# A change to a kernel

A Trainium2 kernel in raw Bass. Each change is traced through the code before it is run; then its result is given, and at the end why.

## The inputs

From the reference program:

~~~python
kernel_name = 'mk_sandwich_d1_jaxref_r4_401f01'
_drawn_inputs = setup_inputs
def setup_inputs(seed: int=0):
    np.random.seed(seed)
    _w = jnp.asarray
    def _L0_attn_setup():
        import jax, jax.numpy as jnp
        import numpy as np
        EMBED_DIM = 256
        NUM_HEADS = 16
        HEAD_DIM = EMBED_DIM // NUM_HEADS
        BATCH = 2
        SEQ = 512
        key = jax.random.key(seed)
        ks = jax.random.split(key, 9)
        f16 = jnp.float16
        def w(k):
            return (jax.random.normal(k, (EMBED_DIM, EMBED_DIM), dtype=jnp.float32) * 0.02).astype(f16)
        def b(k):
            return (jax.random.normal(k, (EMBED_DIM,), dtype=jnp.float32) * 0.02).astype(f16)
        hidden = (jax.random.normal(ks[0], (BATCH, SEQ, EMBED_DIM), dtype=jnp.float32) * 0.5).astype(f16)
        return {'hidden_states': hidden, 'wq': w(ks[1]), 'bq': b(ks[2]), 'wk': w(ks[3]), 'bk': b(ks[4]), 'wv': w(ks[5]), 'bv': b(ks[6]), 'wo': w(ks[7]), 'bo': b(ks[8])}
    _L0_attn_in = _L0_attn_setup()
    def _L0_ffn_setup():
        import jax, jax.numpy as jnp
        import numpy as np
        D, F, E, K = (256, 688, 8, 2)
        key = jax.random.key(seed)
        k0, k1, k2, k3, k4 = jax.random.split(key, 5)
        s = 0.02
        x = jax.random.normal(k0, (2, 128, D), jnp.float32)
        Ws = jax.random.normal(k1, (D, E), jnp.float32) * s
        bs = jnp.zeros((E,), jnp.float32)
        Wg = jax.random.normal(k2, (E, D, F), jnp.float32) * s
        Wu = jax.random.normal(k3, (E, D, F), jnp.float32) * s
        Wd = jax.random.normal(k4, (E, F, D), jnp.float32) * s
        return {'x': x, 'Ws': Ws, 'bs': bs, 'Wg': Wg, 'Wu': Wu, 'Wd': Wd}
    _L0_ffn_in = _L0_ffn_setup()
    _d = {'L0_attn_hidden_states': _L0_attn_in['hidden_states'], 'L0_attn_wq': _L0_attn_in['wq'], 'L0_attn_bq': _L0_attn_in['bq'], 'L0_attn_wk': _L0_attn_in['wk'], 'L0_attn_bk': _L0_attn_in['bk'], 'L0_attn_wv': _L0_attn_in['wv'], 'L0_attn_bv': _L0_attn_in['bv'], 'L0_attn_wo': _L0_attn_in['wo'], 'L0_attn_bo': _L0_attn_in['bo'], 'L0_ffn_Ws': _L0_ffn_in['Ws'], 'L0_ffn_bs': _L0_ffn_in['bs'], 'L0_ffn_Wg': _L0_ffn_in['Wg'], 'L0_ffn_Wu': _L0_ffn_in['Wu'], 'L0_ffn_Wd': _L0_ffn_in['Wd']}
    _x0 = _d['L0_attn_hidden_states']
    _d['L0_attn_hidden_states'] = jax.random.normal(jax.random.fold_in(jax.random.key(seed), 1), (8, 512, 256), dtype=_x0.dtype)
    del _x0
    return _d
def setup_inputs(seed=0):
    import zlib
    import numpy as np
    out = dict(_drawn_inputs(seed))
    spreads = {'L0_ffn_bs': (0.0, 0.1)}
    factors = {}
    for name, (base, spread) in spreads.items():
        noise = np.random.default_rng([zlib.crc32(name.encode()), seed]).standard_normal(out[name].shape)
        drawn = base * np.exp(spread * noise) if base else spread * noise
        out[name] = jnp.asarray(drawn.astype(out[name].dtype))
    for name, factor in factors.items():
        out[name] = (out[name] * factor).astype(out[name].dtype)
    return out
~~~

## The kernel

This version passes the check below. Parts that the changes do not touch are left out, as marked.

~~~python
from contextlib import ExitStack
import concourse.bass as bass
from concourse import mybir
ALU = mybir.AluOpType
ACT = mybir.ActivationFunctionType
AX = mybir.AxisListType
F32 = mybir.dt.float32
F16 = mybir.dt.float16
BF16 = mybir.dt.bfloat16
U32 = mybir.dt.uint32
P = 128
B, T, D = 8, 512, 256
H, HD = 16, 16
KD = D // P
QT = T // P
G, J = 4, 4
NT = B * QT
E, F = 8, 688
FC = -(-F // P)
FR = F - (FC - 1) * P
TILES_OF = ((0,), (1, 3), (2,))
FILLS = [(j, tiles) for tiles in TILES_OF for j in range(J)]
S_FILLS = [((j + J // 2) % J, tiles) for tiles in ((2, 0), (1,), (3,)) for j in range(J)]
CUTS = len(TILES_OF)
NF = len(FILLS)
def width(key_tiles):
    return sum(T - P * kt for kt in key_tiles)
P_COL = {(kt, j): sum(width(tiles) for _, tiles in FILLS[:i]) + width(tiles[:m])
         for i, (j, tiles) in enumerate(FILLS) for m, kt in enumerate(tiles)}
P_COLS = sum(width(tiles) for _, tiles in FILLS)
TOP = 2
TS = 2 * P
REGION = B * T + TS
TILES = (TOP * B * T + E * (TS - 1)) // TS
SPARE_TILES = TILES - TOP * B * T // TS
ROWS = E * REGION + (SPARE_TILES + 1) * TS
RESULTS = B * T + (E + SPARE_TILES + 1) * TS
W = D + 4
FIRST_TILE = 4 * G + 2
# ... lines 40 to 45 stand in the diff
GU_UP = (FC - 1) * P
GU_LAST = 2 * GU_UP
GU = GU_LAST + P // 2 + FR
UP_ROWS = GU - GU_LAST
PV_LAG = 7
LN_EPS = 1e-5
LN_EPS16 = 2.0 ** -24 * 168
# ... lines 53 to 61 left out
        self.eng, self.sem, self.spare, self.base, self.n = eng, sem, spare, 0, 0
# ... lines 63 to 73 left out
def build(nc, x, wq, wk, wv, wo, bq, bk, bv, bo, ws, bs, wg, wu, wd, out):
# ... lines 75 to 78 left out
    with outer:
        def sb(stack, name, shape, dt):
            return stack.enter_context(nc.sbuf_tensor(name, shape, dt))
        def sem(name):
            return outer.enter_context(nc.semaphore(name))
        spare = sem("spare")
        bank = [outer.enter_context(nc.psum_tensor(f"bank{i}", [P, 512], F32)) for i in range(8)]
        keep = {
            "ident": sb(outer, "ident", [P, P], F16),
            "gu": [sb(outer, f"gu_part{i}", [P, E * KD * GU], F16) for i in range(2)],
            "wd": [sb(outer, f"wd_part{i}", [P, E * FC * D], F16) for i in range(2)],
            "slot": sb(outer, "slot", [P, QT, TOP], U32),
            "rows": sb(outer, "rows", [P, QT, TOP, W // 2], F32),
# ... lines 92 to 102 left out
        attention(nc, sb, sem, spare, bank, keep, x, wq, wk, wv, wo, bq, bk, bv, bo, ws, bs, wg, wu, wd,
# ... lines 104 to 113 left out
def scatter_rows(gp, keep, xs_dram, part, parts):
    n = TOP * QT
    for i in range(part * n // parts, (part + 1) * n // parts):
# ... lines 117 to 121 left out
def attention(nc, sb, sem, spare, bank, keep, x, wq, wk, wv, wo, bq, bk, bv, bo, ws, bs, wg, wu, wd,
# ... lines 123 to 127 left out
    with stack:
# ... lines 129 to 142 left out
        mask = sb(stack, "mask", [P, T], F16)
        before = sb(stack, "before", [P, P], F16)
# ... lines 145 to 147 left out
        tile_xT = [sb(stack, f"tile_xT{j}", [P, KD, TS], F16) for j in range(2)]
# ... lines 149 to 171 left out
        xnT = sb(stack, "xnT", [P, KD, T], F16)
        qT = sb(stack, "qT", [P, G, T], F16)
        kT = sb(stack, "kT", [P, G, T], F16)
        va = sb(stack, "va", [P, G, QT, J, HD + 1], F16)
        v16 = sb(stack, "v16", [P, QT, J * HD], F16)
        nmax = sb(stack, "nmax", [P, 2, QT, P], F16)
        pT = sb(stack, "pT", [P, P_COLS], F16)
        gap_y = qT[:, 0:2, :].rearrange("p g t -> p (g t)").bitcast(F32).rearrange("p (t d) -> p t d", d=D)
# ... lines 180 to 191 left out
        unused = sb(stack, "unused", [P, 2, T], F16)
        rden = sb(stack, "rden", [P, QT, J], F32)
        att = sb(stack, "att", [P, QT, D], F16)
        attT = sb(stack, "attT", [P, KD, T], F16)
# ... lines 196 to 205 left out
        h1, h2 = [stage[1][:, :].bitcast(F16)[:, part * FC * D:(part + 1) * FC * D].rearrange("p (c n) -> p c n", c=CP)
                  for part in range(2)]
# ... lines 208 to 215 left out
        den = sb(stack, "den", [P, QT], F32)
        wts = sb(stack, "wts", [P, QT, TOP], F32)
        row = sb(stack, "row", [P, QT, E], F32)
        prow = [sb(stack, f"prow{r}", [P, QT, E], F32) for r in range(TOP)]
        slotf = sb(stack, "slotf", [P, QT, TOP], F32)
        rows16 = keep["rows"][:, :, :, :].bitcast(F16)
# ... lines 222 to 227 stand in the diff
        M16, C16 = M_BANK[:, :].bitcast(F16), C_BANK[:, :].bitcast(F16)
        TILE_XT16 = PV_BANK[:, 0:KD * TS // 2].bitcast(F16)
        spares = pT[:, 0:(SPARE_TILES + 1) * (TS // P) * W].rearrange("p (e t w) -> p e t w", t=TS // P, w=W)
        OUT = PV_BANK[:, :].rearrange("p (t j c) -> p t j c", t=QT, j=J)
        LOGITS_OF = [bank_[:, 0:QT * E].rearrange("p (t e) -> p t e", t=QT) for bank_ in (K_BANK, C_BANK)]
        RANKS_OF = [bank_[:, 64:64 + QT * E].rearrange("p (t e) -> p t e", t=QT) for bank_ in (K_BANK, C_BANK)]
# ... lines 234 to 277 left out
        s_mm = sem("s_mm")
        s_max = sem("s_max")
        st_mm = sem("st_mm")
# ... lines 281 to 288 left out
        e1_ready = sem("e1_ready")
        slot_ready = sem("slot_ready")
        cut_ready = sem("cut_ready")
        ids_ready = sem("ids_ready")
        spare_ready = sem("spare_ready")
        copy_ready = sem("copy_ready")
        zeros_out = sem("zeros_out")
# ... lines 296 to 301 stand in the diff
        lo_ready = sem("lo_ready")
        LAST = G * B - 1
        EARLY_AT = ({"q": (1, 2), "k": (3, 4), "v": (5,), "max": (6, 7), "attT": (7, 8), "xnT": (10, 11)},
                    {"q": (1, 2), "k": (3, 4), "v": (5,), "max": (6, 7), "y0": (0,), "y1": (2,)},
                    {"q": (1, 2), "k": (3, 4), "v": (5,), "max": (6, 7), "xn2T": (11,)},
                    {"q": (1, 2), "k": (3, 4), "v": (5,), "max": (6, 7), "logits": (1,), "ranks": (8,)})
        TILE_AT = ({"q": (1,), "k": (3,), "v": (5,), "max": (7,), "attT": (9,), "xnT": (11,)},
# ... lines 309 to 316 left out
        def evicted_at(grp, what):
            if grp >= FIRST_TILE:
                at = grp * NF + steps(grp, what)[-1]
                return at + 1 if what == "v" else at
            return grp * NF + {"q": 3, "k": 5, "v": 7, "max": 8, "attT": 9, "xnT": 11, "y0": 1, "y1": 3, "xn2T": 12}[what]
# ... lines 322 to 338 left out
        FIRST_PLAN = 3
        NB = CP + 1
        def gap_block(m, n):
            gate_bank, up_bank = S_BANK[(CP * m + min(n, CP - 1)) % 2], ST_BANK[(CP * m + min(n, CP - 1)) % 2]
            if n < CP - 1:
                return slice(0, P), n, slice(0, 2 * TS), gate_bank[:, :], up_bank[:, :]
            if n == CP - 1:
                return slice(0, P), n, slice(0, TS), gate_bank[:, 0:TS], gate_bank[:, TS:2 * TS]
            both = up_bank[:, 0:TS]
            return slice(0, FR), CP - 1, slice(TS, 2 * TS), both[0:FR, :], both[P // 2:P // 2 + FR, :]
# ... lines 349 to 353 left out
        AT_NEXT_NORM = ((0, 0), (0, 1), (0, 1), (0, 5), (0, 6))
# ... lines 355 to 362 left out
        def uses_of():
            use, count = {}, [0, 0, 0]
            def add(what, of, home):
                use[what, of] = (home, count[home])
# ... lines 367 to 372 left out
            for grp in range(G * B):
                for i in range(NF):
# ... lines 375 to 377 left out
            early = tuple(count)
# ... lines 379 to 387 left out
        def wait_taken(eng, key):
            home, n = USE[key]
            eng.wait_ge(TAKEN[home], n + 1)
        def filled(key):
            return FILLED[USE[key][0]]
        def taken(key):
            return TAKEN[USE[key][0]]
        def misc(key):
# ... lines 396 to 403 stand in the diff
                return stage[n % 2][:, :]
            return stage[n % 2][:, 0:KD * F]
        def landed(n):
            return sum(16 * (4 if m % 3 == 1 else 1) for m in range(n % 2, n + 1, 2))
        def places(n, part):
            e, which = n // 3, n % 3
            if which == 1:
                return ((keep["wd"][part][:, e * (FC * D):(e + 1) * (FC * D)], stage_of(n)),)
            dst = keep["gu"][part][:, e * (KD * GU):(e + 1) * (KD * GU)].rearrange("p (k c) -> p k c", k=KD)
# ... lines 413 to 416 left out
        with nc.Block() as block:
            @block.sync
            def _(sp):
                def load_x(dst, b, signal):
                    sp.dma_start(dst[:, :, :], x_v[b, :, :, :]).then_inc(signal, 16)
                def load_piece(n):
                    e, which, signal = n // 3, n % 3, piece_in[n % 2]
                    if n >= 2:
                        sp.wait_ge(lo_ready, n - 1)
                    if which == 1:
                        st = stage[n % 2]
                        sp.dma_start(st[:, 0:(FC - 1) * D].rearrange("p (c d) -> p c d", c=FC - 1),
                                     wd[e, 0:(FC - 1) * P, :].rearrange("(c p) d -> p c d", p=P)).then_inc(signal, 16)
                        for at, rows in ((0, FR), (FR, P // 2 - FR), (P // 2, FR)):
                            sp.dma_start(st[at:at + rows, (FC - 1) * D:FC * D],
                                         wd[e, (FC - 1) * P:(FC - 1) * P + rows, :]).then_inc(signal, 16)
                    else:
                        sp.dma_start(stage_of(n).rearrange("p (k f) -> p k f", k=KD),
                                     (wg, None, wu)[which][e, :, :].rearrange("(k p) f -> p k f", p=P)
                                     ).then_inc(signal, 16)
# ... lines 437 to 444 left out
                    row = sp.value_load(table[0:1, 0, n:n + 1], min_val=0, max_val=ROWS - TS)
                    sp.dma_start(xin[:, :, :], xs_dram[bass.ds(row, TS), :].rearrange("(t p) d -> p t d", p=P)
                                 ).then_inc(tile_in, 16)
                def tile_behind(grp):
                    n = grp + 2 - FIRST_TILE
                    if 0 <= n < EARLY_TILES:
                        load_tile(n)
# ... lines 452 to 464 stand in the diff
                        sp.wait_ge(x1_ready, b)
                        sp.dma_start(x1_v[b - 1, :, :, :], x1[:, :, :]).then_inc(x1_out, 16)
                    load_x(xr_sb, b, xr_in)
                    tile_behind(G * b + 2)
                    tile_behind(G * b + 3)
                    pieces(4, 2 * G)
# ... lines 471 to 484 left out
                load_piece(0)
                sp.wait_ge(zero_ready, 1)
                load_piece(1)
# ... lines 488 to 492 left out
                for n in range(2, EARLY + 2):
                    load_piece(n)
# ... lines 495 to 517 left out
            def _(pool):
# ... lines 519 to 525 left out
                ch.link(gp.iota(spare_ids[:, :, :], [[TS, SPARE_TILES + 1], [1, TS // P]],
                                base=B * T + E * TS, channel_multiplier=TS // P, **any_f))
# ... lines 528 to 538 left out
                for part in keep["gu"]:
                    ch.link(gp.memset(part[:, :].rearrange("p (r c) -> p r c", c=GU)[:, :, GU_LAST + FR:GU_LAST + P // 2],
# ... lines 541 to 548 left out
                diagonal = mask[:, T - P:T]
# ... lines 550 to 569 left out
                def cut(grp, c):
                    pool.wait_ge(p_ready, NF * grp + J * (c + 1) + 2)
                    tiles = TILES_OF[c]
                    at = P_COL[tiles[0], 0]
                    banks = pT[:, at:at + J * width(tiles)].rearrange("p (j n) -> p j n", j=J)
                    for kt in tiles:
                        at = P_COL[kt, 0] - P_COL[tiles[0], 0]
                        diagonal = banks[:, :, at:at + P]
                        last = gp.affine_select(out=diagonal, in_=diagonal, compare_op=ALU.is_ge, fill=0.0, base=0,
                                                pattern=[[0, J], [1, P]], channel_multiplier=-1)
# ... lines 580 to 588 left out
                def tile_low(n, m):
                    pool.wait_ge(h1_ready, 4 * n + m + 1)
                    cols = slice(0, 2 * TS) if m < CP - 1 else slice(0, TS)
# ... lines 592 to 605 left out
                def batch(b):
                    first, in_last, scattering = b == 0, b == B - 1, b >= 2
                    for g in range(G):
                        for c in range(CUTS):
                            at = (g, c)
                            if at == (0, 0) and not in_last:
                                rsqrt(1 if first else 3 * b - 1)
# ... lines 613 to 620 left out
                            if at == (1, 1) and not first:
                                rsqrt(3 * b - (1 if in_last else 0))
                            if at == (2, 0) and not first:
                                rsqrt(3 * b + 1 - (1 if in_last else 0))
                            if c < len(PIECES_AT[b, g]):
                                low_part(PIECES_AT[b, g][c])
# ... lines 627 to 632 left out
                for n in range(EARLY):
# ... lines 634 to 654 left out
                gp.iota(pad_ids, [[TS, E], [1, TS // P]], base=B * T, channel_multiplier=TS // P, **any_f
# ... lines 656 to 668 left out
            def _(act):
# ... lines 670 to 676 left out
                def evict(what, of):
                    key = (what, of)
                    if what == "y0" and of:
                        act.wait_ge(x1_out, 16 * of + 16)
                        act.wait_ge(xn2_ready, of)
# ... lines 682 to 686 left out
                    elif what == "q":
                        last = sc.activation(qT[:, of % G, :], misc(key)[:, :], ACT.Identity,
                                             bias=bq_sb[:, of % G:of % G + 1])
                    elif what == "k":
                        last = sc.activation(kT[:, of % G, :], misc(key)[:, :], ACT.Identity,
                                             bias=bk_sb[:, of % G:of % G + 1])
                    elif what == "v":
                        if of:
                            act.wait_ge(v_out, of)
                        last = sc.activation(v16[:, :, :].rearrange("p t c -> p (t c)"), misc(key)[:, 0:QT * J * HD], ACT.Copy)
                    elif what == "max":
                        last = sc.activation(qT[:, of % G, :], misc(key)[:, :], ACT.Copy)
                    else:
                        half = int(what[1])
# ... lines 701 to 707 stand in the diff
                    last.then_inc(hi_ready, 1)
                def scale_stage(n):
                    act.wait_ge(hi_ready, n + 1)
                    sc.activation(stage_of(n), stage_of(n), ACT.Copy, scale=WSCALE).then_inc(scaled_ready, 1)
                def copy_rows(b):
                    act.wait_ge(xn2_ready, b + 1)
                    sc.activation(rows16[:, :, 1, 0:D], xn2, ACT.Copy).then_inc(copy_ready, 1)
                def take_tile_xT(n):
# ... lines 716 to 720 left out
                    sc.activation(tile_xT[n % 2][:, :, :], TILE_XT16.rearrange("p (k t) -> p k t", k=KD), ACT.Copy
                                  ).then_inc(tile_xT_out, 1)
                def tanh(n, c):
                    rows, cols = slice(0, P if c < FC - 1 else FR), slice(TS * (c % 2), TS * (c % 2) + TS)
                    act.wait_ge(up_mm, FC * n + c + 1)
                    if n == 0 and c == 0:
                        act.wait_ge(lo_ready, PIECES)
# ... lines 728 to 733 left out
                def tile_high(n, part):
                    if n == 0 and part == 0:
                        act.wait_ge(rows_cleared, 1)
                    act.wait_ge(hid_ready, FC * n + (2, 4, 5, 6)[part])
                    if n:
                        act.wait_ge(down_mm, CP * (n - 1) + min(part, CP - 1) + 1)
                    rows, m, cols = ((slice(0, P), 0, slice(0, 2 * TS)), (slice(0, P), 1, slice(0, 2 * TS)),
                                     (slice(0, P), 2, slice(0, TS)), (slice(0, FR), 2, slice(TS, 2 * TS)))[part]
# ... lines 742 to 761 left out
                def batch(b, first, in_last):
                    for g in range(G):
                        grp = G * b + g
                        for i, (j, tiles) in enumerate(FILLS):
                            lo, hi = P_COL[tiles[0], j], P_COL[tiles[0], j] + width(tiles)
                            act.wait_ge(st_mm, NF * grp + i + 1)
                            act.wait_ge(pv_mm, NF * grp + i + 1)
                            sc.activation(pT[:, lo:hi], ST_BANK[i % 2][:, 0:hi - lo], ACT.Exp,
                                          scale=1.0 / INV_SCALE).then_inc(p_ready, 1)
                            n = grp - FIRST_TILE
                            if n >= 1 and i == 0:
                                tile_high(n - 1, 3)
                            if n >= 0 and i in (4, 8, 10):
                                tile_high(n, (4, 8, 10).index(i))
                            if n >= 0 and i in AT_UP:
# ... lines 777 to 782 stand in the diff
                                take_tile_xT(n + 1)
                            if (g, i) == (3, 2) and not first:
                                copy_rows(b - 1)
                            if (g, i) == (3, 5) and not first:
                                weight(b - 1)
                            if i in (3, 7) and i // 4 < len(PIECES_AT[b, g]):
                                high_part(PIECES_AT[b, g][i // 4])
                            if i in (4, 8) and i // 4 <= len(PIECES_AT[b, g]):
                                scale_stage(PIECES_AT[b, g][i // 4 - 1])
                evict("xnT", 0)
                for g in range(G - 1):
# ... lines 794 to 799 stand in the diff
                evict("max", 0)
                for n in range(2, EARLY):
                    high_part(n)
                    scale_stage(n)
                act.wait_ge(zeros_out, 16)
                for b in range(B):
                    batch(b, b == 0, b == B - 1)
# ... lines 807 to 849 left out
            def _(dve):
# ... lines 851 to 860 left out
                v.memset(nmax[:, 1, :, :], 0.0).then_inc(pv_mm, NF)
# ... lines 862 to 880 left out
                def bias_v(grp):
# ... lines 882 to 884 left out
                    bias = bv_sb[:, 64 * g:64 * (g + 1)].rearrange("p (j d) -> p j d", j=J)
                    v.tensor_tensor(va[:, g, :, :, 0:HD], v16[:, :, :].rearrange("p t (j d) -> p t j d", j=J),
                                    bias.unsqueeze(1).broadcast_to([P, QT, J, HD]), ALU.add).then_inc(v_out, 1)
                def maxima(grp, g, i):
                    j, tiles = S_FILLS[i]
                    at = 0
                    dve.wait_ge(s_mm, NF * grp + i + 1)
                    for qt in tiles:
                        n = P * (qt + 1)
                        last = v.tensor_tensor_reduce(
                            out=unused[:, i % 2, at:at + n], in0=S_BANK[i % 2][:, at:at + n], in1=mask[:, T - n:T],
                            scale=-1.0, scalar=3.0e38, op0=ALU.add, op1=ALU.min,
                            accum_out=nmax[:, g % 2, qt, 32 * j + HD:32 * j + HD + 1])
                        at += n
                    last.then_inc(s_max, 1)
                def take_att(grp, g):
                    dve.wait_ge(pv_mm, NF * (grp + 2))
                    o = PV_BANK[:, :].rearrange("p (t j c) -> p t j c", t=QT, j=J)
                    ch.link(v.reciprocal(rden[:, :, :], o[:, :, :, HD]))
                    v.tensor_tensor(att[:, :, 64 * g:64 * (g + 1)].rearrange("p t (j d) -> p t j d", j=J), o[:, :, :, 0:HD],
                                    rden[:, :, :].unsqueeze(3).broadcast_to([P, QT, J, HD]), ALU.mult).then_inc(att_out, 1)
# ... lines 906 to 973 left out
                def slots(b, at):
# ... lines 975 to 994 left out
                    elif at == 3:
                        ch.settle()
                        v.tensor_copy(slot[:, :, :], slotf[:, :, :])
                        v.tensor_copy(keep["rows"][:, :, :, :].bitcast(U32)[:, :, :, D // 2], ids[:, :, :])
                        v.tensor_copy(keep["rows"][:, :, :, D // 2 + 1], wts[:, :, :]
                                      ).then_inc(slot_ready, 1)
                        ch.mark(v.tensor_scalar(ids[:, :, :], ids[:, :, :], float(T), None, ALU.add))
                def next_norm(b, n, at, first=False):
                    if at in (0, 1):
                        if at == 0:
                            dve.wait_ge(x_in, 16 * b + 16)
                        norm_stats(x_sb, at)
                    elif at == 2:
                        norm_moments(n)
                    elif at in (3, 4):
                        if at == 3 and not first:
                            wait_filled(dve, ("xnT", b - 1))
                        last = norm_scale(xn, x_sb, n, at - 3)
                        if at == 4:
                            last.then_inc(xn_ready, 1)
# ... lines 1015 to 1047 left out
                def gate(n, c):
                    rows, cols = slice(0, P if c < FC - 1 else FR), slice(TS * (c % 2), TS * (c % 2) + TS)
# ... lines 1050 to 1052 left out
                def product(n, c):
                    rows, cols = slice(0, P if c < FC - 1 else FR), slice(TS * (c % 2), TS * (c % 2) + TS)
# ... lines 1055 to 1058 left out
                def tile_last_low(n):
                    dve.wait_ge(h1_ready, 4 * n + 4)
                    cols = slice(TS, 2 * TS)
                    v.tensor_tensor(h1[P // 2:P // 2 + FR, CP - 1, cols], hid[0:FR, CP - 1, cols],
                                    h1[0:FR, CP - 1, cols], ALU.subtract).then_inc(low_ready, 1)
                def batch(b, first, in_last):
                    for g in range(G):
# ... lines 1066 to 1068 left out
                            wait_filled(dve, ("max", grp))
                        n = grp - FIRST_TILE
                        for i in range(NF):
                            if n >= 0 and i % 2:
                                gate(n, i // 2)
                                product(n, i // 2)
                            if ahead:
# ... lines 1076 to 1082 stand in the diff
                                if g == 1 and not first:
                                    wait_filled(dve, ("attT", b - 1))
                                take_att(grp - 1, (g - 1) % G)
                            for k, at in enumerate(AT_NEXT_NORM):
                                if at == (g, i) and not in_last:
                                    next_norm(b + 1, 1 if first else 3 * b - 1, k)
                            for k, at in enumerate(AT_FINISH):
                                if at == (g, i) and not first:
                                    finish(b - 1, 3 * b - (1 if in_last else 0), k)
                            for k, at in enumerate(AT_PLAN):
                                if at == (g, i) and b >= FIRST_PLAN:
                                    plan(b - FIRST_PLAN, k)
                            for k, at in enumerate(AT_ROUTE):
                                if at == (g, i) and not first:
                                    route(b - 1, k)
                            for k, at in enumerate(AT_SLOTS):
                                if at == (g, i) and not first:
                                    slots(b - 1, k)
# ... lines 1101 to 1107 stand in the diff
                dve.wait_ge(const_ready, 1)
                for g in range(G - 1):
                    bias_v(g)
                dve.wait_ge(pv_mm, NF)
                for i in range(NF):
                    maxima(0, 0, i)
                for i in range(NF):
# ... lines 1115 to 1123 left out
                for at in range(len(AT_PLAN)):
                    plan(B - FIRST_PLAN, at)
# ... lines 1126 to 1192 left out
            def _(pe):
                mm = nc.tensor.matmul
# ... lines 1195 to 1198 left out
                def transpose4(key, src, halves):
# ... lines 1200 to 1202 left out
                    for k in halves:
                        for t in range(QT):
                            last = nc.tensor.transpose(target[:, T * k + P * t:T * k + P * (t + 1)],
# ... lines 1206 to 1208 left out
                def project(key, weights, halves):
                    if 0 in halves:
                        wait_free(key)
                    for k in halves:
                        last = mm(misc(key)[:, :], weights[:, k, key[1] % G, :], xnT[:, k, :],
                                  start=(k == 0), stop=(k == KD - 1))
                    if KD - 1 in halves:
                        last.then_inc(filled(key), 1)
                def project_v(grp):
                    key, g = ("v", grp), grp % G
                    wait_free(key)
                    for t in range(QT):
                        for k in range(KD):
# ... lines 1222 to 1241 stand in the diff
                    g = grp % G
                    if half == 0:
                        pe.wait_ge(s_max, NF * (grp + 1))
                        wait_free(("max", grp))
                        mm(Q_BANK[:, :], ident[:, :], qT[:, g, :], start=True, stop=False)
                    else:
                        for t in range(QT):
                            last = mm(Q_BANK[:, P * t:P * (t + 1)], nmax[:, g % 2, t, :], ident[:, :],
                                      start=False, stop=(t == QT - 1))
                        last.then_inc(q_filled, 1)
                def values(grp, i):
                    g = grp % G
                    j, tiles = FILLS[i]
# ... lines 1255 to 1258 left out
                    if j == 0:
                        pe.wait_ge(cut_ready, CUTS * grp + i // J + 1)
                    for kt in tiles:
                        for qt in range(kt, QT):
                            at = P_COL[kt, j] + P * (qt - kt)
                            last = mm(OUT[:, qt, j, 0:HD + 1], pT[:, at:at + P], va[:, g, kt, j, :],
                                      start=(i == 0 and qt == 0), stop=(i == NF - 1 and qt == QT - 1))
                    last.then_inc(pv_mm, 1)
                def project_out(b, half):
# ... lines 1268 to 1270 left out
                    for t in (2 * half, 2 * half + 1):
                        for k in range(KD):
                            last = mm(misc(key)[:, D * (t % 2):D * (t % 2 + 1)], attT[:, k, P * t:P * (t + 1)],
                                      wo_sb[:, k, :], start=(k == 0), stop=(k == KD - 1))
                    last.then_inc(filled(key), 1)
                def logits(b):
# ... lines 1277 to 1279 left out
                    for t in range(QT):
                        for s in range(3 * KD):
                            last = mm(LOGITS_OF[1 - USE[key][0]][:, t, :], attT[:, s // 3, P * t:P * (t + 1)],
                                      ws_part[:, s // 3, s % 3, :], start=(s == 0), stop=(s == 3 * KD - 1))
                    last.then_inc(filled(key), 1)
                def ranks(b):
# ... lines 1286 to 1288 left out
                    for t in range(QT):
                        for s in range(t + 1):
                            mm(RANKS_OF[1 - USE[key][0]][:, t, :], (before if s == t else ones)[:, :], both[:, s, :],
                               start=(s == 0), stop=(s == t))
                    for s in range(QT):
                        last = mm(TOTAL_OF[1 - USE[key][0]], ones[:, :], both[:, s, :], start=(s == 0), stop=(s == QT - 1))
# ... lines 1295 to 1304 left out
                def tile_up(n, c, col):
# ... lines 1306 to 1315 left out
                    for target, at, width_ in sources:
                        for s in range(2 * KD):
                            k, part = s // 2, s % 2
                            last = mm(target, keep["gu"][part][:, bass.ds(col + (k * GU + at), width_)],
                                      tile_xT[n % 2][:, k, :], start=(s == 0), stop=(s == 2 * KD - 1))
                    last.then_inc(up_mm, 1)
                def tile_down(n, c, col):
# ... lines 1323 to 1328 left out
                    for s, (h, rows, w) in enumerate(products):
# ... lines 1330 to 1333 left out
                        for t in range(TS // P):
                            at = (c % 2) * TS + t * P
                            last = mm(Y_BANK[:, D * t:D * (t + 1)], h[0:rows, c // 2, at:at + P],
                                      keep["wd"][w][0:rows, bass.ds(col + c * D, D)],
# ... lines 1338 to 1345 left out
                def batch(b, first, in_last):
                    for g in range(G):
                        grp = G * b + g
                        ahead, n = grp + 2 <= LAST, grp - FIRST_TILE
                        if n >= 0:
                            before_, expert[0] = expert[0], expert_of(n)
                        wait_taken(pe, ("max", grp))
# ... lines 1353 to 1364 stand in the diff
                            for m in VALUES_AT.get(i, ()):
                                if m == 0 and -1 <= n:
                                    pe.wait_ge(tile_xT_out, n + 2)
                                values(grp, m)
                            for what in NAMES:
                                of, at = subject(grp, what), steps(grp, what)
                                if of is None or i not in at:
                                    continue
                                halves = range(KD) if len(at) == 1 else (at.index(i),)
                                if what in ("q", "k"):
                                    if of % G == 0:
                                        wait_taken(pe, ("xnT", of // G))
                                    project((what, of), wq_sb if what == "q" else wk_sb, halves)
                                elif what == "v":
                                    project_v(of)
                                elif what == "max":
                                    for half in halves:
                                        add_maxima(of, half)
                                elif what == "attT":
                                    pe.wait_ge(att_out, G * b)
                                    transpose4((what, of), att, halves)
                                elif what == "xnT":
                                    pe.wait_ge(xn_ready, of + 1)
                                    transpose4((what, of), xn, halves)
                                elif what in ("y0", "y1"):
                                    project_out(of, int(what[1]))
                                elif what == "xn2T":
                                    pe.wait_ge(xn2_ready, of + 1)
                                    transpose4((what, of), xn2, halves)
                                elif what == "logits":
                                    logits(of)
                                else:
                                    ranks(of)
                            if -1 <= n and i == AT_TILE_T:
                                tile_transpose(n + 1)
                            if n >= 0 and i in AT_UP:
                                tile_up(n, AT_UP[i], expert[0] * (KD * GU))
                            if n >= 0 and i in AT_DOWN:
                                tile_down(n, AT_DOWN[i], expert[0] * (FC * D))
                            if n >= 1 and i in AT_LATE_DOWN:
                                tile_down(n - 1, AT_LATE_DOWN[i], before_ * (FC * D))
                pe.wait_ge(const_ready, 1)
                pe.wait_ge(xn_ready, 1)
                transpose4(("xnT", 0), xn, range(KD))
# ... lines 1409 to 1415 stand in the diff
                            pe.wait_ge(s_max, n - 1)
                        scores_qk(grp, i)
                for g in range(G - 1):
                    project(("q", g), wq_sb, range(KD))
                    project(("k", g), wk_sb, range(KD))
                    project_v(g)
                wait_taken(pe, ("q", G - 2))
# ... lines 1423 to 1428 left out
                for i in range(NF):
# ... lines 1430 to 1433 left out
                def gap_ups(m, c, col):
# ... lines 1435 to 1439 left out
                    elif k == 0:
                        pe.wait_ge(s_max, NF * G * B)
                        pe.wait_ge(p_ready, NF * G * B + 2)
                    gate_bank, up_bank = S_BANK[k % 2], ST_BANK[k % 2]
                    last = None
                    for half in range(2):
                        n, cols = 2 * c + half, slice(TS * half, TS * (half + 1))
# ... lines 1447 to 1454 left out
                        for target, at, width_ in sources:
                            for s in range(2 * KD):
                                kd, part = s // 2, s % 2
                                last = mm(target, keep["gu"][part][:, bass.ds(col + (kd * GU + at), width_)],
                                          tile_xT[(WOVEN + m) % 2][:, kd, :], start=(s == 0), stop=(s == 2 * KD - 1))
                    last.then_inc(gap_up, 1)
                def gap_downs(m, col):
                    pe.wait_ge(tile_y_ready, WOVEN + m)
                    for c in range(FC):
# ... lines 1464 to 1468 left out
                        for s, (h, rows, w) in enumerate(products):
# ... lines 1470 to 1473 left out
                            for t in range(TS // P):
                                at = (c % 2) * TS + t * P
                                last = mm(Y_BANK[:, D * t:D * (t + 1)], h[0:rows, c // 2, at:at + P],
                                          keep["wd"][w][0:rows, bass.ds(col + c * D, D)],
# ... lines 1478 to 1481 left out
                for m in range(GAP):
                    now = following
                    gap_ups(m, 0, now * (KD * GU))
# ... lines 1485 to 1490 left out
                    gap_ups(m, 1, now * (KD * GU))
                    if m == 4:
                        ranks(B - 1)
                    gap_ups(m, 2, now * (KD * GU))
# ... lines 1495 to 1504 left out
def experts(nc, sb, sem, spare, bank, keep, x1_all, x1_in, x1_dram, xs_dram, ys_dram, out):
# ... lines 1506 to 1511 left out
    PAIR = 2
    ys_v = ys_dram[0:B * T, :].rearrange("(i t p) d -> i p t d", t=TT, p=P)
    out_v = out.rearrange("b (h t p) d -> (b h) p t d", t=TT, p=P)
    ident, gu_part, wd_part = keep["ident"], keep["gu"], keep["wd"]
    stack = ExitStack()
    with stack:
# ... lines 1518 to 1561 left out
        def block_of(n):
            if n < CP - 1:
                return slice(0, P), n, slice(0, 2 * TS), G_BANK[n][:, :], U_BANK[n][:, :]
            c = CP - 1
            if n == c:
                return slice(0, P), c, slice(0, TS), G_BANK[c][:, 0:TS], G_BANK[c][:, TS:2 * TS]
            both = U_BANK[c][:, 0:TS]
            return slice(0, FR), c, slice(TS, 2 * TS), both[0:FR, :], both[P // 2:P // 2 + FR, :]
# ... lines 1570 to 1572 left out
        with nc.Block() as block:
# ... lines 1574 to 1597 left out
            def _(pool):
# ... lines 1599 to 1609 left out
                def store(h, j, first=False):
                    hold(pool, y_ready, 2 * h + j + 2, spare)
                    if not first:
# ... lines 1613 to 1633 left out
            def _(act):
# ... lines 1635 to 1668 left out
                def root(m):
                    lo = PAIR * m
                    act.wait_ge(var_ready, lo + PAIR)
                    sc.activation(std[:, lo:lo + PAIR, :], mv[:, lo:lo + PAIR, :, 1], ACT.Sqrt, bias=eps[:, 0:1]
# ... lines 1673 to 1686 left out
            def _(dve):
# ... lines 1688 to 1690 left out
                def tile(h, j, first):
                    i = 2 * h + j
                    dve.wait_ge(xin_in[j], 16 * h + 16)
                    if not first:
# ... lines 1695 to 1738 left out
                def inverse(m):
                    lo = PAIR * m
                    dve.wait_ge(std_ready, m + 1)
                    v.reciprocal(rstd[:, lo:lo + PAIR, :], std[:, lo:lo + PAIR, :]).then_inc(inverse_ready, 1)
                def offset(m):
                    lo = PAIR * m
                    dve.wait_ge(inverse_ready, m + 1)
                    v.scalar_tensor_tensor(shift[:, lo:lo + PAIR, :], mv[:, lo:lo + PAIR, :, 0], -1.0,
                                           rstd[:, lo:lo + PAIR, :], ALU.mult, ALU.mult).then_inc(shift_ready, 1)
# ... lines 1748 to 1759 left out
            def _(pe):
                mm = nc.tensor.matmul
# ... lines 1762 to 1768 left out
                def up(i, j, c, col):
                    last = None
                    for half in range(2):
                        n, cols = 2 * c + half, slice(TS * half, TS * (half + 1))
# ... lines 1773 to 1778 left out
                        else:
                            sources = ((U_BANK[c][:, 0:TS], GU_LAST, GU - GU_LAST),)
                        for dst, at, width in sources:
                            for s in range(2 * KD):
                                k, part = s // 2, s % 2
                                last = mm(dst[0:width, :], gu_part[part][:, bass.ds(col + (k * GU + at), width)],
# ... lines 1785 to 1788 left out
                def down(i, col, is_last):
                    following = None
                    for c in range(FC):
# ... lines 1792 to 1799 left out
                        for s, (h, rows, w) in enumerate(full if c < FC - 1 else last_chunk):
                            for t in range(TT):
# ... lines 1802 to 1806 left out
                                last = mm(Y_BANK[t][:, 0:D], h[0:rows, c // 2, at:at + P],
# ... lines 1808 to 1811 left out
                def tile(h, j, is_last, expert):
                    i = 2 * h + j
                    col_gu, col_d = expert * (KD * GU), expert * (FC * D)
# ... lines 1815 to 1833 left out
_OUT = ("out_0", (B, T, D), "float32")
def kernel(**inputs):
# ... lines 1836 to 1839 left out
    def by_head(w):
        w = w.T.reshape(KD, P, G, J, HD)
        r = np.zeros((KD, P, G, J, 32), w.dtype)
        r[..., :HD] = w
        return np.ascontiguousarray(r.reshape(KD, P, G, P).transpose(1, 0, 2, 3))
    def bias_by_head(b, fill):
        r = np.zeros((G, J, 32), b.dtype)
        r[..., :HD] = b.reshape(G, J, HD)
        r[..., HD] = fill
        return np.ascontiguousarray(r.reshape(G, P).T)
    def by_slice(w):
        return np.ascontiguousarray(w.T.reshape(KD, P, D).transpose(1, 0, 2))
    arrays = {
# ... lines 1853 to 1858 left out
        "wg": a["L0_ffn_Wg"], "wu": a["L0_ffn_Wu"], "wd": a["L0_ffn_Wd"],
# ... lines 1860 to 1867 left out
~~~

## The check

Each version is built for the chip and then run in the instruction-level simulator with its race detector on. The run must end, and the outputs must be finite and agree with the reference within bounds. A version can fail by a data race, a semaphore race, a deadlock, NaN or inf, wrong values, a read of memory that it has not written, or a refusal by the build. The simulator fills memory that was never written with NaN and refuses most reads of bytes that still belong to an earlier tile.

## Change 1, to the kernel above

~~~diff
--- before.py
+++ after.py
@@ -40,6 +40,7 @@
 M_MAX = B * T // TS
 WOVEN = G * B - FIRST_TILE
 GAP = 7
+HOT = 16
 EARLY_TILES = WOVEN + GAP
 LATER_TILES = TILES - EARLY_TILES
 CP = FC // 2
@@ -222,6 +223,12 @@
         slot, xn2 = keep["slot"], rows16[:, :, 0, 0:D]
         ids = sb(stack, "ids", [P, QT, TOP], F32)
         spare_ids = sb(stack, "spare_ids", [P, SPARE_TILES + 1, TS // P], F32)
+        last_gu = [part[:, (E - 1) * KD * GU:E * KD * GU].rearrange("p (k c) -> p k c", k=KD) for part in keep["gu"]]
+        last_wd = [part[:, (E - 1) * FC * D:E * FC * D] for part in keep["wd"]]
+        alone = [part[:, k, T * m:T * (m + 1)] for part in last_gu for k in range(KD) for m in range(2)]
+        alone += [part[:, T * m:T * (m + 1)] for part in last_wd for m in range(FC * D // T)]
+        alone += [part[:, :, :].rearrange("p k t -> p (k t)") for part in tile_xT]
+        k_alone = [alone[J * g:J * (g + 1)] for g in range(G)]
         S_BANK, ST_BANK = (bank[0], bank[1]), (bank[2], bank[3])
         PV_BANK, Q_BANK, K_BANK, M_BANK = bank[4], bank[5], bank[6], bank[7]
         X_BANK, Y_BANK, C_BANK = K_BANK, M_BANK, Q_BANK
@@ -296,6 +303,8 @@
         dve_chain = sem("dve_chain")
         ws_chain = sem("ws_chain")
         y16_ready = sem("y16_ready")
+        alone_zero = sem("alone_zero")
+        alone_in = sem("alone_in")
         piece_in = [sem(f"piece_in{j}") for j in range(2)]
         hi_ready = sem("hi_ready")
         scaled_ready = sem("scaled_ready")
@@ -396,8 +405,10 @@
             return MISC[USE[key][0]]
         PIECES = 3 * E
         EARLY = 6
-        PIECES_AT = {(b, g): tuple(range(EARLY + 2 * (G * b + g), min(EARLY + 2 * (G * b + g) + 2, PIECES)))
+        HELD = 3 * (E - 1)
+        PIECES_AT = {(b, g): tuple(range(EARLY + 2 * (G * b + g), min(EARLY + 2 * (G * b + g) + 2, HELD)))
                      for b in range(B) for g in range(G)}
+        PIECES_AT[HOT // G, 0], PIECES_AT[HOT // G, 1] = (HELD, HELD + 1), (HELD + 2,)
         def stage_of(n):
             which = n % 3
             if which == 1:
@@ -452,13 +463,15 @@
                 def batch(b):
                     first = EARLY + 2 + 2 * G * b
                     def pieces(lo, hi):
-                        for n in range(first + lo, min(first + hi, PIECES)):
+                        for n in range(first + lo, min(first + hi, HELD + 2)):
                             load_piece(n)
                     pieces(0, 2)
                     tile_behind(G * b)
                     if b < B - 2:
                         sp.wait_ge(xn_ready, b + 2)
                         load_x(x_sb, b + 2, x_in)
+                    if b == HOT // G:
+                        load_piece(HELD + 2)
                     pieces(2, 4)
                     tile_behind(G * b + 1)
                     if b:
@@ -701,7 +714,16 @@
                         last = sc.activation(y[:, 2 * half:2 * half + 2, :],
                                              misc(key)[:, :].rearrange("p (t d) -> p t d", t=2), ACT.Copy)
                     last.then_inc(taken(key), 1)
+                def spread_k(of):
+                    wait_taken(act, ("k", of))
+                    act.wait_ge(alone_zero, 1)
+                    for j in range(J):
+                        act.dma_start(k_alone[of % G][j][32 * j:32 * j + 32, :], kT[32 * j:32 * j + 32, of % G, :]
+                                      ).then_inc(alone_in, 16)
                 def high_part(n):
+                    if n == HELD:
+                        act.wait_ge(st_mm, NF * HOT)
+                        act.wait_ge(s_mm, NF * (HOT + 2))
                     act.wait_ge(piece_in[n % 2], landed(n))
                     for dst, src in places(n, 0):
                         last = sc.activation(dst, src, ACT.Copy, scale=WSCALE)
@@ -777,6 +799,8 @@
                                 tanh(n, AT_UP[i])
                             for what, of in EVICT_AT.get(NF * grp + i, ()):
                                 evict(what, of)
+                            if i == 6 and grp + 3 < HOT + 2:
+                                spread_k(grp + 3)
                             if n >= 1 and i == 5:
                                 take_tile_y(n - 1)
                             if -1 <= n and i == AT_TILE_T:
@@ -794,6 +818,7 @@
                     evict("q", g)
                     evict("k", g)
                     evict("v", g)
+                    spread_k(g)
                 for n in range(2):
                     high_part(n)
                     scale_stage(n)
@@ -1076,7 +1101,7 @@
                                 maxima(grp + 2, (g + 2) % G, i)
                             if n >= 1 and i == 1:
                                 tile_last_low(n - 1)
-                            if (b, g, i) == (FIRST_PLAN, 0, 7):
+                            if (grp, i) == (HOT + 1, 11):
                                 dve.wait_ge(lo_ready, PIECES)
                                 v.memset(h1[P // 4:P // 2, CP - 1, TS:2 * TS], 0.0).then_inc(rows_cleared, 1)
                             if i == AT_TAKE_ATT and not (first and g == 0):
@@ -1101,7 +1126,12 @@
                             for what, of in EVICT_AT.get(NF * grp + i - 1, ()):
                                 if what == "v":
                                     bias_v(of)
-                for at in range(len(AT_NEXT_NORM)):
+                for at in range(3):
+                    next_norm(0, 0, at, first=True)
+                for n, rows in enumerate(alone):
+                    last = v.memset(rows, 0.0)
+                last.then_inc(alone_zero, 1)
+                for at in range(3, len(AT_NEXT_NORM)):
                     next_norm(0, 0, at, first=True)
                 dve.wait_ge(bias_ready, 2)
                 dve.wait_ge(w_in, 16 * 10)
@@ -1222,20 +1252,26 @@
                             last = mm(misc(key)[:, 64 * t:64 * (t + 1)], xnT[:, k, P * t:P * (t + 1)],
                                       wv_sb[:, k, 64 * g:64 * (g + 1)], start=(k == 0), stop=(k == KD - 1))
                     last.then_inc(filled(key), 1)
-                def scores_qk(g, i):
-                    (j, tiles), at = S_FILLS[i], 0
+                def scores_qk(grp, i):
+                    (j, tiles), at, g = S_FILLS[i], 0, grp % G
+                    spread = grp < HOT + 2
+                    rows = slice(0, P) if spread else slice(32 * j, 32 * j + 32)
+                    keys = k_alone[g][j] if spread else kT[:, g, :]
                     for qt in tiles:
                         n = P * (qt + 1)
-                        last = mm(S_BANK[i % 2][:, at:at + n], qT[32 * j:32 * j + 32, g, P * qt:P * (qt + 1)],
-                                  kT[32 * j:32 * j + 32, g, 0:n], start=True, stop=True)
+                        last = mm(S_BANK[i % 2][:, at:at + n], qT[rows, g, P * qt:P * (qt + 1)],
+                                  keys[rows, 0:n], start=True, stop=True)
                         at += n
                     last.then_inc(s_mm, 1)
-                def scores_kq(g, i):
-                    (j, tiles), at = FILLS[i], 0
+                def scores_kq(grp, i):
+                    (j, tiles), at, g = FILLS[i], 0, grp % G
+                    spread = grp < HOT
+                    rows = slice(0, P) if spread else slice(32 * j, 32 * j + 32)
+                    keys = k_alone[g][j] if spread else kT[:, g, :]
                     for kt in tiles:
                         n = T - P * kt
-                        last = mm(ST_BANK[i % 2][:, at:at + n], kT[32 * j:32 * j + 32, g, P * kt:P * (kt + 1)],
-                                  qT[32 * j:32 * j + 32, g, P * kt:T], start=True, stop=True)
+                        last = mm(ST_BANK[i % 2][:, at:at + n], keys[rows, P * kt:P * (kt + 1)],
+                                  qT[rows, g, P * kt:T], start=True, stop=True)
                         at += n
                     last.then_inc(st_mm, 1)
                 def add_maxima(grp, half):
@@ -1353,12 +1389,14 @@
                         if ahead:
                             wait_taken(pe, ("q", grp + 2))
                             wait_taken(pe, ("k", grp + 2))
+                            if grp + 2 < HOT + 2:
+                                pe.wait_ge(alone_in, 16 * J * (grp + 3))
                         for i in range(NF):
                             pe.wait_ge(p_ready, NF * grp + i + 1)
-                            scores_kq(g, i)
+                            scores_kq(grp, i)
                             if ahead:
                                 pe.wait_ge(s_max, NF * (grp + 2) + i - 1)
-                                scores_qk((g + 2) % G, i)
+                                scores_qk(grp + 2, i)
                             if grp:
                                 for m in LATE_AT.get(i, ()):
                                     values(grp - 1, m)
@@ -1409,7 +1447,7 @@
                 pe.wait_ge(w_in, 16 * 10)
                 wait_taken(pe, ("xnT", 0))
                 def first_scores(grp):
-                    wait_taken(pe, ("k", grp))
+                    pe.wait_ge(alone_in, 16 * J * (grp + 1))
                     for i in range(NF):
                         n = NF * grp + i
                         if n >= 2:
~~~

### Trace

1. Hunks in order.
 - `HOT = 16`.
 - `alone`: sixteen [128,512] F16 views onto expert 7's parts of `gu` and `wd` and onto `tile_xT`, in fours as `k_alone`.
 - New semaphores `alone_zero` and `alone_in`.
 - `HELD = 21`; `PIECES_AT` stops at piece 20; pieces 21, 22 move to group 16 and 23 to group 17.
 - SP: `pieces` stops at 22; `load_piece(23)` is in batch 4.
 - ACT: `spread_k` issues four DMAs per group, `kT` to `k_alone`; `high_part(21)` gets two waits; calls come at i == 6 and in the prologue.
 - DVE: the `h1` memset moves to group 17, i = 11; sixteen zero memsets are added.
 - PE: score matmuls contract over 128 rows; waits on `alone_in`.

2. Shapes of `alone`. KD = 2, FC = 6, GU_UP = 640, GU_LAST = 1280, FR = 48, T = 512. The `gu` views are columns 0..1023 for two parts and two k, making 8. FC*D = 1536 gives 3 slices per `wd` part, making 6. `tile_xT` holds KD*TS = 512 columns, making 2. The total is 16, four for each g. The pool memset of `gu` padding starts at column GU_LAST+FR = 1328, above 1023, so the two do not meet. No SBUF is added.

3. Are the matmuls legal and of the same value? `qT[rows, g, ...]` is 128 rows against `k_alone[g][j]` with 128 rows. Only rows 32j..32j+31 are nonzero there, because the DMA writes exactly those rows into a zeroed area. The other heads' `qT` rows are finite, written over all partitions by `qT[:, of % G, :]`, and are multiplied by zero. The product is unchanged. Bank outputs are the same as before.

4. Are the zeros down before the DMA and the matmul? DVE works in order and `last.then_inc(alone_zero, 1)` is on the sixteenth memset; ACT holds `act.wait_ge(alone_zero, 1)` before its first DMA. PE follows through `alone_in`. DVE reaches the memsets after `next_norm` 0..2, which need only the x load, so no circle shows in the printed lines.

5. Is `kT` read before it is written, or overwritten under the DMA? `wait_taken(act, ("k", of))` precedes the DMA. `kT[:, g]` is next written by `evict("k", of+4)` in group of+1; PE had already waited for all DMAs of `of` at the start of group of-2, and the eviction follows PE's fill. Closed by that chain.

6. Is `k_alone` reused too early? `spread_k(of+4)` comes at group of+1, i = 6, after `act.wait_ge(st_mm, NF*grp+7)`. PE's `scores_kq` of group `of` and `scores_qk` of `of` (done in group of-2) are earlier in PE's order, and matmuls complete in order. For of = 4: issued in group 1 at i = 6, and group 0's reads are over.

7. The end of the hot phase. The last `spread_k` is at grp = 14, of = 17. `scores_qk` uses spread copies up to group 17, in PE's group 15; `scores_kq` up to group 15. `high_part(21)` waits for `st_mm` 12*16 = 192 and `s_mm` 12*18 = 216, which are exactly those. It runs at group 16, i = 3, when both have been issued. `tile_xT` is first written as a tile from group 17, later still.

8. Pieces and SP. The prologue loads 0..7, batch 0 loads 8..15, batch 1 loads 16..22. Piece 22 waits for `lo_ready` 21, and piece 20 is processed in group 7, so it loads. Piece 23 waits for `lo_ready` 22, meaning piece 21's low part, in group 16; SP has already issued that batch's x load. ACT takes piece 23 at group 17, i = 3, pool in the same group, and DVE waits for 24 at group 17, i = 11. `tile_high(0, 0)` waits for `rows_cleared` in group 18. No circle is visible.

9. Can a wait on `alone_in` be met by the wrong increments in the steady phase? PE waits 64*(grp+3) at the start of group grp. The DMAs for grp+3 are issued at i = 6 of that group, after ACT saw `st_mm` 12*grp+7, which PE raises after this wait. At that moment only groups 0..grp+2 can have incremented: the wait is the full total. Example grp = 5: 512, from 8 groups times 64. Sound.

10. The same question for the prologue. ACT runs `evict("q"), evict("k"), evict("v"), spread_k(g)` for g = 0, 1, 2. Nothing printed in `spread_k` waits for the DMAs of the previous g: it waits for its own k eviction and for `alone_zero`, which is 1 from then on. So up to twelve DMAs, all incrementing the one `alone_in`, can be in flight.

11. PE's side: `first_scores` now does `pe.wait_ge(alone_in, 16 * J * (grp + 1))`, 64 for group 0 and 128 for group 1. The calls themselves are not printed. The definition precedes the projection loop, whose body is printed whole, and `wait_taken(pe, ("q", G - 2))` comes before the next left-out lines. Therefore PE starts the first wait after ACT evicted q of group 2, and by ACT's order `spread_k(0)` and `spread_k(1)` are already issued.

12. Can 64 be reached without group 0 complete? Each DMA covers 32 partitions, so 16 engines each post +1. The Trainium skill's page on DMA says completion is not FIFO per issuing engine, and that two DMAs in flight sharing a semaphore can pass a wait before the earlier one has landed. Fifteen engines finishing five DMAs each give 75 while the sixteenth has finished none of group 0's four. The wait for 64 then passes with parts of `k_alone[0]` still zero. The wait for 128 has the same hole when `spread_k(2)` is in flight. Being on one ACT queue does not order them.

13. Does another wait cover this? The original `wait_taken(pe, ("k", grp))` was replaced, and it would only prove the eviction. `evict("v", g)` waits for `v_out`, a DVE event independent of these DMAs. Elsewhere the loads are arranged one in flight per semaphore (`piece_in[n % 2]` with `lo_ready`, `x_in` behind `xn_ready`), or waited for as a total such as `w_in` at 160. So no printed line closes the prologue.

14. Weighing. Space, reuse, piece order and matmul values all hold. The remaining fault is the partial-count wait in `first_scores`, met at the very start: increments of group 1 or 2 can satisfy a wait meant for group 0 or 1. A data race on `k_alone` follows from it, but the ambiguous semaphore comes first. The doubt is whether the detector counts DMAs of one queue as ordered. The forecast is a semaphore race.

Verdict before the run: it fails with a semaphore race (chance of passing: 29 in 100).

### Result

The version failed with a semaphore race.

~~~text
SemaphoreRace: PE (I-7176) waits for semaphore $175 alone_in >= 64, which can be met by Activation (I-1812) (incremented it to 16), Activation (I-1813) (incremented it to 32), Activation (I-1814) (incremented it to 48), Activation (I-1815) (incremented it to 64) and also by Activation (I-1825) (incremented it to 80), Activation (I-1826) (incremented it to 96), Activation (I-1827) (incremented it to 112), Activation (I-1828) (incremented it to 128): on hardware the wait may pass after either.
~~~

## Trying a fix

Step 12 found this fault. The message's `alone_in >= 64` is `first_scores(0)`; I-1812 to I-1815 are the DMAs of `spread_k(0)`, I-1825 to I-1828 those of `spread_k(1)`. The same slip affects 128. A repair must count all three prologue calls: 192.

~~~diff
--- before.py
+++ after.py
@@ -1448,5 +1448,5 @@
                 wait_taken(pe, ("xnT", 0))
                 def first_scores(grp):
-                    pe.wait_ge(alone_in, 16 * J * (grp + 1))
+                    pe.wait_ge(alone_in, 16 * J * (G - 1))
                     for i in range(NF):
                         n = NF * grp + i
~~~

The prologue issues 3 * 4 * 16 = 192, and `spread_k(3)` follows `st_mm` of group 0, likely after every call of `first_scores`. The wait is then a full total. PE has already issued the projections for group 2, so ACT can reach `spread_k(2)` and no circle is visible. The remaining risk is a fault the first one hid, in the held pieces or in left-out lines; the steady waits recount soundly. Chance of passing: 83 in 100.

The patched version passed the check.

The run confirms that a full count of 192 removes the message; no chip ran it. It cures the fault but adds order: `first_scores(0)` reads the copies of `spread_k(0)`, yet waits for all three calls, giving up that overlap. "must count all three prologue calls" is too strong: one semaphore per g, waiting for 64, would also do. That every `first_scores` call comes before `spread_k(3)` was a guess at left-out lines.

## Why change 1 failed

When a wait counts DMAs, an increment that it does not count is safe only if it is ordered after the wait or after the increments that the wait counted. The copies of a later `spread_k` were ordered after neither. The message shows this, and the Trainium skill's DMA page gives the hardware side.

Before the change PE read `kT` itself, and `wait_taken(pe, ("k", grp))` covered ACT's eviction; no DMA stood between them. A chip would be harmed too: PE could read `k_alone` rows still zero.

The trace in hindsight. The forecast was right. Step 12, with step 10, decided it, and both hold; the example of fifteen engines recounts.

Step 13 is false in one clause: a `which == 1` piece puts four DMAs on one `piece_in`, so not one is in flight. That is safe because `landed(n)` counts all four and piece n + 2 waits for `lo_ready`.

The result settles step 14's doubt for this wait: the checker does not count the increments of these DMAs, all of one queue, as ordered.

The patched version changes the one wait in `first_scores` and leaves the lines of steps 2 to 9 as they were. The steady waits of step 9 passed unchanged, as full totals.

To carry over. When a change adds several DMAs that count on one semaphore and a consumer waits for a partial total, check whether each later group is ordered after that wait, or after the increments that the wait counts; if it is ordered after neither, the count does not show which group has landed.
